# A change to a kernel

A Trainium2 kernel in raw Bass. Each change is traced through the code before it is run; then its result is given, and at the end why.

## The inputs

From the reference program:

~~~python
kernel_name = 'mk_flamingo_gated_d1_seqx_r8_75d11d'
~~~

The reference program's inputs, by name, type and shape:

~~~text
x: float32 [4, 512, 128]
ctx_1024: float32 [4, 77, 128]
mask_BxS2_bk0: bool [4, 77]
g_xattn: float32 [1]
g_ffn: float32 [1]
L0_xattn_W_Q: float32 [128, 128]
L0_xattn_b_Q: float32 [128]
L0_xattn_W_K: float32 [128, 128]
L0_xattn_b_K: float32 [128]
L0_xattn_W_V: float32 [128, 128]
L0_xattn_b_V: float32 [128]
L0_xattn_W_O: float32 [128, 128]
L0_xattn_b_O: float32 [128]
L0_ffn_Wr: float32 [128, 8]
L0_ffn_Wg: float32 [8, 128, 64]
L0_ffn_Wu: float32 [8, 128, 64]
L0_ffn_Wd: float32 [8, 64, 128]
L0_ffn_Sg: float32 [128, 128]
L0_ffn_Su: float32 [128, 128]
L0_ffn_Sd: float32 [128, 128]
L0_ffn_expert_bias: float32 [8]
~~~

## The kernel

This version passes the check below. Parts that the changes do not touch are left out, as marked.

~~~python
from contextlib import ExitStack
import concourse.bass as bass
from concourse import mybir
F32 = mybir.dt.float32
F32R = mybir.dt.float32r
U8 = mybir.dt.uint8
ALU = mybir.AluOpType
ACT = mybir.ActivationFunctionType
AX = mybir.AxisListType
P = 128
B = 4
S = 512
D = 128
NT = S // P
H = 16
DH = D // H
LK = 77
G = 4
HG = H // G
GR = HG * DH
TERMS = 3
KR = TERMS * GR
MR = 2 * H
GK = HG * LK
HALF = 2 * GK
NC = 5
CH = 2 * NC
GS = 436
E = 8
RR = 4 * E
FE = 64
# ... lines 32 to 34 left out
QB = 3
# ... lines 36 to 41 left out
MAXJ = [(0, 6), (6, 12), (12, 16)]
def chunk_rows(c):
    return min(P, HALF - P * c)
def kx_parts(half, c):
    parts = []
    if P * c < GK:
        parts.append((2 * half, 2 * half * GS + P * c))
    if P * c + chunk_rows(c) > GK:
        parts.append((2 * half + 1, 2 * half * GS + P + P * c))
    return parts
STEP = {
# ... lines 53 to 76 stand in the diff
        order += [("mx", b, n) for b, n in max_due(step)]
        for stage in ("mt", "k"):
            order += [(stage, b) for b in due(stage, step)]
        order += [("vr", b, i) for b, i in repeats_due(step)]
        order += [("rt", b) for b in due("rt", step)]
    return order
# ... lines 83 to 86 left out
def build(nc, x, ctx, mask, mask_t, g_att, g_ffn, w_q, b_q, b_qx, w_k, b_k, w_v, b_v, w_o, b_o,
          w_r, w_g, w_u, w_d, s_g, s_u, s_d, e_bias, out):
    with ExitStack() as stack:
# ... lines 90 to 95 left out
        X = sb("X", [P, B, NT, D])
        XR = sb("XR", [P, B, NT, D])
        CTX = sb("CTX", [LK, B, D])
        MASK8 = sb("MASK8", [LK, B, LK], U8); MASKT = sb("MASKT", [LK, B], U8)
        WQ = sb("WQ", [D, D]); WK = sb("WK", [D, D]); WV = sb("WV", [D, D]); WO = sb("WO", [D, D])
        BQ = sb("BQ", [D, 1]); BV = sb("BV", [D, 1]); BO = sb("BO", [P, D])
        BK = sb("BK", [KR, G]); BQX = sb("BQX", [KR, G])
# ... lines 103 to 106 left out
        ID = sb("ID", [P, P])
# ... lines 108 to 113 left out
        SEL = sb("SEL", [LK, 3, LK])
        VER = sb("VER", [P, NC, B])
        BD = sb("BD", [P, NC, H // 2, DH])
        MK = sb("MK", [KR, HG])
        MI = sb("MI", [P, H])
        TILE = sb("TILE", [P, NT])
        SELE0 = sb("SELE0", [P, E])
        SELE = sb("SELE", [P, E, FE], F32R)
# ... lines 122 to 124 left out
        INV = sb("INV", [LK, B, LK]); RV = sb("RV", [LK, B])
        NV = sb("NV", [LK, B]); NV1 = sb("NV1", [LK, B]); RNV = sb("RNV", [LK, B])
        VC = sb("VC", [LK, B]); ALLM = sb("ALLM", [LK, B]); VE = sb("VE", [LK, B])
        AI = sb("AI", [LK, B, 2, LK])
        CTK = sb("CTK", [D, B, LK]); CTV = sb("CTV", [D, B, 3 * LK])
        ST1 = sb("ST1", [P, B, NT, 6]); MV1 = sb("MV1", [P, B, NT, 2])
        VE1 = sb("VE1", [P, B, NT]); RS1 = sb("RS1", [P, B, NT])
# ... lines 132 to 135 left out
        KX = sb("KX", [KR + MR, QB, G * GS], F32R)
        VBD = sb("VBD", [P, QB, NC, 2, P])
        MX = sb("MX", [P, B, NT, H])
# ... lines 139 to 159 left out
        sring = [ps("sring0"), ps("sring1")]
        acc = [ps("acc0"), ps("acc1")]
        pre = ps("pre")
        post = ps("post")
        rw_bank, y_bank = acc[0], [pre, acc[1]]
        d_x = [sem(f"d_x{b}") for b in range(B)]
        d_mask = sem("d_mask"); d_ctx = sem("d_ctx"); d_att = sem("d_att"); d_ffn = sem("d_ffn")
        d_wq = sem("d_wq"); d_wk = sem("d_wk"); d_wv = sem("d_wv"); d_gate = sem("d_gate"); d_bq = sem("d_bq"); d_bq1 = sem("d_bq1")
        d_bk = sem("d_bk")
# ... lines 169 to 172 left out
        const_ready = sem("const_ready")
        xb_ready = sem("xb_ready"); rs1_ready = sem("rs1_ready"); rs2_ready = sem("rs2_ready")
        ex_ready = sem("ex_ready"); wffn_ready = sem("wffn_ready")
        dve = sem("dve")
        prep = sem("prep")
        var1_ready = sem("var1_ready"); xn_ready = sem("xn_ready"); ql_ready = sem("ql_ready")
        ct_ready = sem("ct_ready"); cv_ready = sem("cv_ready"); ks_ready = sem("ks_ready"); ver_ready = sem("ver_ready"); den_ready = sem("den_ready")
        mhl_ready = sem("mhl_ready")
        bias_ready = sem("bias_ready")
        drained = sem("drained")
# ... lines 183 to 186 left out
        wqx_ready = sem("wqx_ready"); q0h_ready = sem("q0h_ready"); q0l_ready = sem("q0l_ready")
        ct_done = sem("ct_done"); q0_done = sem("q0_done")
        tanh_ready = sem("tanh_ready"); ind_ready = sem("ind_ready"); m0_ready = sem("m0_ready")
        xnt_ready = sem("xnt_ready"); qh_ready = sem("qh_ready"); kx_ready = sem("kx_ready")
        exp_ready = sem("exp_ready"); ln_ready = sem("ln_ready"); rd_ready = sem("rd_ready")
        x2h_ready = sem("x2h_ready"); silu_ready = sem("silu_ready")
        filled = sem("filled")
        t1_done = sem("t1_done"); q_done = sem("q_done"); bo_done = sem("bo_done")
        s_done = sem("s_done"); pv_done = sem("pv_done");
# ... lines 196 to 203 stand in the diff
            return ap.rearrange("b (p t) d -> b p t d", t=NT)[b]
        def col(ap):
            return ap.rearrange("(p o) -> p o", o=1)
        def on_all(ap, n):
            return ap.rearrange("(o k) -> o k", o=1).to_broadcast([n, ap.shape[0]])
# ... lines 209 to 217 stand in the diff
            sp.dma_start(X[:, 2], tok(x, 2)).then_inc(d_x[2], 16)
            sp.dma_start(X[:, 3], tok(x, 3)).then_inc(d_x[3], 16)
            def send_q(b):
                if b >= QB:
                    sp.wait_ge(s_done, CH * (b - QB + 1))
                sp.wait_ge(qh_ready, b)
                for term, src in enumerate((QH, QH, QL)):
                    if src is QL:
                        sp.wait_ge(ql_ready, b)
                    for g in range(G):
# ... lines 228 to 230 left out
            def send_max(b):
                if b >= QB:
                    sp.wait_ge(s_done, CH * (b - QB + 1))
                sp.wait_ge(drained, DRAIN[("mt", b)] + 1)
                for t in range(NT):
                    sp.dma_start(QX[KR:KR + MR, b % QB, :, P * t:P * t + P].bitcast(F32),
                                 MT[MR * t:MR * t + MR, b % 2].bitcast(F32).unsqueeze(1).to_broadcast([MR, G, P])).then_inc(d_m[b], 16)
            sp.dma_start(WGU[:, 0, 0:EC * P].rearrange("d (e f) -> d e f", e=E), w_g.rearrange("e d f -> d e f")).then_inc(d_ffn, 16)
            sp.dma_start(WGU[:, 1, 0:EC * P].rearrange("d (e f) -> d e f", e=E), w_u.rearrange("e d f -> d e f")).then_inc(d_ffn, 16)
            sp.dma_start(WGU[:, 0, EC * P:], s_g).then_inc(d_ffn, 16)
            sp.dma_start(WGU[:, 1, EC * P:], s_u).then_inc(d_ffn, 16)
            sp.dma_start(WD[:, 0:EC, :], w_d.rearrange("(c e) f d -> (e f) c d", c=EC)).then_inc(d_ffn, 16)
# ... lines 243 to 250 left out
            for b in range(B - 1):
                sp.wait_ge(out_ready, b + 1)
                sp.dma_start(tok(out, b), OUT[:, b % 2]).then_inc(d_out[b], 16)
            for half in range(2):
                tiles = slice(NT // 2 * half, NT // 2 * (half + 1))
                sp.wait_ge(out_ready, B + half)
                sp.dma_start(tok(out, B - 1)[:, tiles], OUT[:, (B - 1) % 2, tiles]).then_inc(d_out[B - 1], 16)
            for b in range(B):
                sp.wait_ge(d_out[b], 32 if b == B - 1 else 16)
        @block.gpsimd
        def _(pool):
            steps = [0]
            def step(ins):
                steps[0] += 1
                ins.then_inc(pool_step, 1)
                pool.wait_ge(pool_step, steps[0])
            step(pool.memset(ID[:], 0.0))
            pool.affine_select(out=ID[:], in_=ID[:], compare_op=ALU.not_equal, fill=1.0, base=0,
                               pattern=[[-1, P]], channel_multiplier=1).then_inc(const_ready, 1)
# ... lines 270 to 291 stand in the diff
            pool.dma_start(BV[:], col(b_v)).then_inc(d_att, 16)
            pool.dma_start(BO[:], on_all(b_o, P)).then_inc(d_att, 16)
            pool.dma_start(EB[:], on_all(e_bias, P)).then_inc(d_att, 16)
            for e in range(E):
                last = pool.memset(RANK[:, e:e + 1], float(E - e))
# ... lines 297 to 302 stand in the diff
                pool.tensor_tensor(XR[:, b], X[:, b], BIAS[:].unsqueeze(1).to_broadcast([P, NT, D]), ALU.add).then_inc(xb_ready, 1)
            def denominators(b):
                if b == 0:
                    pool.wait_ge(ver_ready, 1)
                if b >= QB:
                    pool.wait_ge(pv_done, CH * (b - QB + 1))
                pool.tensor_tensor(VBD[:, b % QB].rearrange("p c a (t n) -> p c (a t) n", t=2)[:, :, 1:3], BD[:].rearrange("p c h d -> p c (h d)").unsqueeze(2).to_broadcast([P, NC, 2, D // 2]),
                                   VER[:, :, b:b + 1].unsqueeze(3).to_broadcast([P, NC, 2, D // 2]), ALU.mult).then_inc(den_ready, 1)
            pool.wait_ge(d_ffn, 16 * 7)
            pool.tensor_copy(WGUH[:], WGU[:]).then_inc(wffn_ready, 1)
            pool.tensor_copy(WRX[:, 0], WR[:]).then_inc(wffn_ready, 1)
            pool.wait_ge(wffn_ready, 2)
            pool.tensor_tensor(WRX[:, 1], WR[:], WRX[:, 0].bitcast(F32), ALU.subtract).then_inc(wffn_ready, 1)
# ... lines 316 to 334 stand in the diff
                    pool.wait_ge(var2_ready, b + 1)
                    rstd(MV2, VE2, RS2, b, rs2_ready)
                for b in due("pick", now):
                    pool.wait_ge(dm_ready, b + 1)
                    pool.tensor_tensor(EX[:, b], EULER[:], DM[:, b], ALU.pow).then_inc(ex_ready, 1)
# ... lines 340 to 345 stand in the diff
                act.dma_start(BQX[GR * term:GR * term + GR, :], b_qx).then_inc(d_bq, 16)
            def repeated(wx, w):
                return act.activation(wx, w[:].rearrange("p (g r) -> p g r", g=G).unsqueeze(2).to_broadcast([D, G, TERMS, GR]), ACT.Copy)
            act.wait_ge(d_wq, 16)
            repeated(WQX, WQ).then_inc(wqx_ready, 1)
            act.wait_ge(d_wk, 16)
            repeated(WKX[:], WK).then_inc(wqx_ready, 1)
            def xnt(b):
                act.wait_ge(t1_done, b + 1)
                if b == 2:
                    act.wait_ge(q0_done, G)
                if b == 3:
                    act.wait_ge(q_done, 1)
                act.activation(XNT[:, b % 2], pre[:], ACT.Copy).then_inc(xnt_ready, 1)
            def qh(b):
                act.wait_ge(q_done, b)
# ... lines 362 to 375 stand in the diff
                act.activation(QX[0:KR, 0, g], Q0_BANK[g][0:KR, :], ACT.Identity, bias=BQX[:, g:g + 1]).then_inc(q0h_ready, 1)
            def indicator(s):
                act.activation(KX[KR:KR + MR, s].rearrange("p (g c) -> p g c", g=G)[:, :, 0:GK]
                               .rearrange("p g (h k) -> p g h k", h=HG),
                               MI[KR:KR + MR, :].rearrange("p (g h) -> p g h", g=G).unsqueeze(3).to_broadcast([MR, G, HG, LK]),
                               ACT.Copy).then_inc(ind_ready, 1)
            def kx(b, heads=range(HG)):
                act.wait_ge(ks_ready, b + 1)
                if b >= QB:
                    act.wait_ge(s_done, CH * (b - QB + 1))
                for h in heads:
                    act.activation(KX[0:KR, b % QB].rearrange("p (g c) -> p g c", g=G)[:, :, LK * h:LK * h + LK],
                                   KS[:, b % 2].bitcast(F32), ACT.Copy, scale=MK[:, h:h + 1]).then_inc(kx_ready, 1)
            def exp(n):
# ... lines 390 to 393 left out
                act.activation(PROB[0:rows, n % PR], sring[n % 2][0:rows, :], ACT.Exp, scale=DH ** -0.5).then_inc(exp_ready, 1)
            def inverse(b, half):
                n = 2 * b + half
                num, den = (slice(0, 64), slice(64, P)) if half == 0 else (slice(64, P), slice(0, 64))
                act.wait_ge(pv_done, NC * (n + 1))
                act.activation(LD[num], acc[n % 2][den, :], ACT.Ln).then_inc(ln_ready, 1)
                act.wait_ge(ln_ready, n + 1)
                if n >= 2:
                    act.wait_ge(at_ready, n - 1)
                act.activation(RD[num], LD[num], ACT.Exp, scale=-1.0).then_inc(rd_ready, 1)
# ... lines 404 to 435 stand in the diff
                    act.wait_ge(drained, DRAIN[("up", n - 2)] + 1)
                act.activation(SL[:, n % 2], sring[n % 2][:], ACT.Silu).then_inc(silu_ready, 1)
            for now in range(CHUNKS + FFN):
                if now < CHUNKS:
                    exp(now)
                else:
                    silu(now - CHUNKS)
# ... lines 443 to 448 stand in the diff
                    qh(b)
                for b in range(2, B):
                    if 0 <= now - STEP["kx"][b] < HG:
                        kx(b, [now - STEP["kx"][b]])
                for b in due("x2h", now):
                    x2h(b)
        @block.vector
        def _(v):
            steps = [0]
            def step(ins):
                steps[0] += 1
                ins.then_inc(dve, 1)
                v.wait_ge(dve, steps[0])
            def mark(ins):
                steps[0] += 1
                ins.then_inc(dve, 1)
                return steps[0]
# ... lines 466 to 474 left out
            def ln1_stats(b):
                v.wait_ge(d_x[b], 16)
                stats(X, ST1, MV1, b, var1_ready)
            def ln1_apply(b):
                v.wait_ge(rs1_ready, b + 1)
                if b >= 2:
                    v.wait_ge(t1_done, b - 1)
                for t in range(NT):
                    v.tensor_scalar(XN[:, b % 2, t], X[:, b, t], MV1[:, b, t, 0:1], RS1[:, b, t:t + 1],
                                    ALU.subtract, ALU.mult).then_inc(xn_ready, 1)
# ... lines 485 to 490 left out
            def first_queries(g):
                lo = slice(2 * GR, KR)
                v.wait_ge(q0h_ready, g + 1)
                v.scalar_tensor_tensor(QX[lo, 0, g], Q0_BANK[g][lo, :], BQX[lo, g:g + 1], QX[lo, 0, g].bitcast(F32),
                                       ALU.add, ALU.subtract).then_inc(q0l_ready, 1)
# ... lines 496 to 498 left out
            def keys_k(b):
                bank = full(("k", b))
                v.tensor_tensor(KF[:, b % 2], bank[0:KR, 0:GK].rearrange("p (g k) -> p g k", g=G),
                                BK[:].unsqueeze(2).to_broadcast([KR, G, LK]), ALU.add).then_inc(drained, 1)
                v.wait_ge(drained, DRAIN[("k", b)] + 1)
                if b >= 2:
                    v.wait_ge(kx_ready, HG * (b - 1))
                step(v.tensor_copy(KS[:, b % 2], KF[:, b % 2]))
                lo = slice(GR, 2 * GR)
                v.tensor_tensor(KS[lo, b % 2], KF[lo, b % 2], KS[lo, b % 2].bitcast(F32), ALU.subtract).then_inc(ks_ready, 1)
            def keys_vr(b, i):
                bank = full(("vr", b, i))
                first, last = 4 * i, min(4 * i + 4, NC)
                if i == 0 and b >= QB:
                    v.wait_ge(pv_done, CH * (b - QB + 1))
                v.tensor_tensor(VBD[:, b % QB, first:last].rearrange("p c a (t n) -> p c (a t) n", t=2)[:, :, 0:4:3],
                                bank[:, 0:(last - first) * D].rearrange("p (c a n) -> p c a n", a=2, n=D // 2),
                                BD[:, first:last].rearrange("p c h d -> p c (h d)").unsqueeze(2).to_broadcast([P, last - first, 2, D // 2]),
# ... lines 517 to 524 stand in the diff
                hl = MHL[:, b].rearrange("p t g m r -> p (t g) m r")
                step(v.tensor_scalar(hl[:, :, 0, :], mx, -1.0, None, ALU.mult))
                v.scalar_tensor_tensor(hl[:, :, 1, :], mx, -1.0, hl[:, :, 0, :].bitcast(F32), ALU.mult, ALU.subtract).then_inc(mhl_ready, 1)
            def max_rows(b):
                bank = full(("mt", b))
                if b == 3:
                    v.wait_ge(d_m[1], 16 * NT)
                v.tensor_copy(MT[:, b % 2], bank[:, 0:P]).then_inc(drained, 1)
            def first_rows():
                bank = full(("mt", 0))
# ... lines 535 to 538 left out
                last.then_inc(drained, 1)
            def routing_rows(b):
                v.tensor_tensor(RWT[:, b].rearrange("p (t n) -> p t n", t=NT), full(("rt", b))[:, 0:P].unsqueeze(1).to_broadcast([P, NT, P]),
                                TILE[:].unsqueeze(2).to_broadcast([P, NT, P]), ALU.mult).then_inc(drained, 1)
# ... lines 543 to 549 left out
            def last_normalise(part):
                n = 2 * B - 1
                num, den, toks = slice(64, P), slice(0, 64), slice(S // 2 * part, S // 2 * (part + 1))
# ... lines 553 to 590 left out
            def first_pick(b):
                v.wait_ge(lg_ready, b + 1)
                v.wait_ge(const_ready, CONST_RANK)
# ... lines 594 to 599 left out
            def route_weights(b):
# ... lines 601 to 604 left out
                mark(v.tensor_tensor(RA[:, b], OH[:, b, 0], over_experts(W1[:, b]), ALU.mult))
                step(v.tensor_tensor(RB[:, b], OH[:, b, 1], over_experts(W2[:, b]), ALU.mult))
                step(v.tensor_tensor(RW[:, b], RA[:, b], RB[:, b], ALU.add))
                if b == 0:
                    v.wait_ge(const_ready, CONST_RHL)
                step(v.tensor_copy(RHL[:, b, :, 0:E], RW[:, b]))
                v.tensor_tensor(RHL[:, b, :, E:2 * E], RW[:, b], RHL[:, b, :, 0:E].bitcast(F32), ALU.subtract).then_inc(rhl_ready, 1)
            def finish_rows(b):
                v.wait_ge(y_done, b + 1)
                if b >= 2:
# ... lines 615 to 642 stand in the diff
                v.wait_ge(dve, mark_a)
                for b in range(b0, b1):
                    last = v.scalar_tensor_tensor(AI[:, b, 0], INV[:, b], RV[:, b:b + 1], AI[:, b, 0], ALU.mult, ALU.add)
# ... lines 646 to 667 stand in the diff
                bank = full(("up", n))
                if n < HR:
                    v.wait_ge(pv_done, CHUNKS - HR + n + 1)
# ... lines 671 to 675 left out
                if n == FFN - 1:
                    for at in (slice(0, S // 2), slice(S // 2, S)):
                        v.tensor_tensor(HID[:, n % HR, at], SL[:, n % 2, at], bank[:, at], ALU.mult).then_inc(last_hidden, 1)
                elif c == FC - 1:
                    v.tensor_tensor(HID[:, n % HR], SL[:, n % 2], bank[:], ALU.mult).then_inc(drained, 1)
                else:
                    v.wait_ge(rw_done, EC * b + c + 1)
                    v.tensor_tensor(AR[:, n % 2], SL[:, n % 2], rw_bank[:], ALU.mult).then_inc(ar_ready, 1)
                    v.wait_ge(ar_ready, EC * b + c + 1)
                    v.tensor_tensor(HID[:, n % HR], AR[:, n % 2], bank[:], ALU.mult).then_inc(drained, 1)
            for now in range(CHUNKS + FFN):
                if now >= CHUNKS:
                    hidden(now - CHUNKS)
                for half in range(2):
                    for b in due(f"normalise{half}", now):
                        normalise(b, half)
                for part in due("last_normalise", now):
                    last_normalise(part)
                for b, n in max_due(now):
                    maximum(b, n)
                for b in due("split_max", now):
# ... lines 697 to 702 stand in the diff
                    v.tensor_scalar(WOG[:], WO[:], TG[:, 0:1], None, ALU.mult).then_inc(prep, 1)
                    v.tensor_copy(BVB[:], BV[:].to_broadcast([D, P])).then_inc(prep, 1)
                for _ in due("bias", now):
                    v.wait_ge(bo_done, 1)
                    v.scalar_tensor_tensor(BIAS[:], BO[:], TG[:, 0:1], post[:, 0:D], ALU.mult, ALU.add).then_inc(bias_ready, 1)
                for b in due("mt", now):
                    max_rows(b)
                for b in due("k", now):
                    keys_k(b)
# ... lines 712 to 736 left out
            for half in range(2):
                v.wait_ge(y_done, B + half)
                tiles = slice(NT // 2 * half, NT // 2 * (half + 1))
                v.tensor_tensor(OUT[:, (B - 1) % 2, tiles], (y_bank[(B - 1) % 2], post)[half][:].rearrange("p (t d) -> p t d", t=NT)[:, tiles],
                                XR[:, B - 1, tiles], ALU.add).then_inc(out_ready, 1)
        @block.tensor
        def _(pe):
            def drained_bank(use):
                n = DRAIN[use]
# ... lines 746 to 765 stand in the diff
                    at = 2 * LK * (b - 2 * pair)
                    last = pe.matmul(post[:, at:at + 2 * LK], CTX[:, b], AI[:, b].rearrange("p a k -> p (a k)"), start=True, stop=True)
                if pair == 1:
                    for c in range(NC):
                        at = P * c % LK
                        last = pe.matmul(post[:, 4 * LK + B * c:4 * LK + B * c + B], SEL[:].rearrange("p a k -> p (a k)")[:, at:at + P], VE[:],
                                         start=True, stop=True)
                last.then_inc(ct_done, 1)
            def first_queries(g):
# ... lines 775 to 781 stand in the diff
                last.then_inc(filled, 1)
            def keys_vr(b, i):
                bank = drained_bank(("vr", b, i))
                pe.wait_ge(cv_ready, b // 2 + 1)
                for c in range(4 * i, min(4 * i + 4, NC)):
                    at = P * c % LK
                    last = pe.matmul(bank[:, D * (c - 4 * i):D * (c - 4 * i + 1)], CTV[:, b, at:at + P], WV[:], start=True, stop=True)
# ... lines 789 to 796 stand in the diff
                    at = GS * g + LK * (h - HG * g)
                    last = pe.matmul(bank[:, LK * (h - h0):LK * (end - h0)], QX[0:KR, b % QB, g, P * t:P * t + P],
                                     KX[0:KR, b % QB, at:at + LK * (end - h)], start=True, stop=True)
                    h = end
                last.then_inc(filled, 1)
            def max_rows(b):
                bank = drained_bank(("mt", b))
                pe.wait_ge(mhl_ready, b + 1)
                pe.transpose(bank[:, 0:P], MHL[:, b].rearrange("p t g m r -> p (t g m r)").bitcast(F32), ID[:]).then_inc(filled, 1)
# ... lines 806 to 831 left out
            def project(b):
# ... lines 833 to 842 left out
            def logits(b):
# ... lines 844 to 846 left out
                for t in range(NT):
                    toks = slice(P * t, P * t + P)
                    at = 2 * E * t
# ... lines 850 to 852 left out
            def routing_rows(b):
                pe.wait_ge(rhl_ready, b + 1)
                bank = drained_bank(("rt", b))
                pe.transpose(bank[:, 0:P], RHL[:, b].rearrange("p t r -> p (t r)").bitcast(F32), ID[:]).then_inc(filled, 1)
            def split_product(bank, w, c, b, done):
                at = slice(P * c, P * c + P)
# ... lines 859 to 861 left out
            def gate_up(n):
# ... lines 863 to 869 left out
                if c < EC:
# ... lines 871 to 876 left out
                    pe.matmul(rw_bank[:], SELE[:, 2 * c:2 * c + 2].rearrange("p e f -> p (e f)"), RWT[:, b], start=True, stop=True).then_inc(rw_done, 1)
            def down(n):
                b, k = n // FC, n % FC
                b, c = ffn_chunk(n)
                bank = y_bank[b % 2]
                if n < FFN - 1:
                    pe.wait_ge(drained, DRAIN[("up", n)] + 1)
# ... lines 884 to 892 left out
                for t in range(NT):
                    if n == FFN - 1 and t % (NT // 2) == 0:
                        pe.wait_ge(last_hidden, t // (NT // 2) + 1)
                    if b == B - 1 and t == NT // 2:
                        bank = post
                    last = pe.matmul(bank[:, D * t:D * t + D], HID[:, n % HR, P * t:P * t + P], WDG[:, c],
                                     start=(k == 0 and t in first), stop=(k == FC - 1 and t in final), skip_group_check=True)
                    if n == FFN - 1 and t == NT // 2 - 1:
# ... lines 901 to 931 stand in the diff
                    if now % CH == 0:
                        pe.wait_ge(ind_ready, min(now // CH + 1, QB))
                        if now > 0:
# ... lines 935 to 940 left out
                for b, n in max_due(now):
                    if n == 0:
                        pe.wait_ge(kx_ready, HG * (b + 1))
                        pe.wait_ge(d_q[b], 16 * TERMS * G)
# ... lines 945 to 949 left out
                for _ in due("bo", now):
                    pe.wait_ge(prep, PREP_BVB)
                    pe.wait_ge(ver_ready, 1)
                    pe.matmul(post[:, 0:D], BVB[:], WOG[:], start=True, stop=True).then_inc(bo_done, 1)
# ... lines 954 to 996 left out
~~~

## The check

Each version is built for the chip and then run in the instruction-level simulator with its race detector on. The run must end, and the outputs must be finite and agree with the reference within bounds. A version can fail by a data race, a semaphore race, a deadlock, NaN or inf, wrong values, a read of memory that it has not written, or a refusal by the build. The simulator fills memory that was never written with NaN and refuses most reads of bytes that still belong to an earlier tile. The race detector takes semaphore waits and drains, with what follows from them, as order. Queue order serves between TensorE's matmuls and transposes, except in the row-tile case below; on another engine it does not order a compute instruction's write after an earlier compute instruction's read, whatever the distance. It also counts as data races, when nothing orders them, two engines on one PSUM bank and 32-partition quadrant, reads included; two matmuls from different row tiles of one tiling mode into one bank and quadrant; and two Pool instructions in which different Q7 cores both read or both write the same 16 partitions, the cores being counted from each operand's start partition. A wait on an engine's compute instruction covers its earlier compute instructions. Most reads of SBUF or PSUM bytes last written under another tensor's name are refused, padding included.

## Change 1, to the kernel above

~~~diff
--- before.py
+++ after.py
@@ -53,24 +53,26 @@
     "ln1_stats": [None, None, 0, 6], "ln1_apply": [None, None, 1, 8],
     "t1": [None, None, 2, 12], "xnt": [None, None, 1, 12], "q": [None, None, 3, 14],
     "qh": [None, None, 2, 12], "ql": [None, None, 4, 14],
-    "k": [None, None, 4, 14], "kx": [None, None, 4, 14], "vr": [1, 5, 8, 16], "den": [None, None, None, 16],
-    "mx": [None, 0, 9, 20], "split_max": [None, 6, 16, 26], "mt": [None, 7, 17, 27],
+    "k": [None, None, 4, 14], "kx": [None, 0, 4, 14], "vr": [1, 5, 8, 16], "den": [None, None, None, 16],
+    "mx": [None, 1, 9, 20], "split_max": [None, 7, 16, 26], "mt": [None, 8, 17, 27],
     "inverse0": [9, 16, 25, 37], "normalise0": [10, 18, 27, 39], "inverse1": [12, 22, 31, None], "normalise1": [14, 24, 33, None],
     "last_normalise": [41, 42],
     "project": [15, 24, 34, 47], "residual": [15, 25, 35, 47], "ln2": [17, 27, 36, 48], "t2": [18, 28, 39, 49],
     "x2h": [17, 27, 38, 49], "x2l": [18, 28, 39, 49], "logits": [19, 29, 41, 50], "sum": [19, 30, 41, 49], "first_pick": [20, 31, 44, 49], "pick": [22, 32, 45, 50],
     "weights": [24, 34, 46, 52], "rt": [27, 35, 48, 54],
-    "wo": [0], "bo": [1], "bias": [6],
+    "wo": [0], "bo": [1], "bias": [2], "consts": [0],
 }
 def due(stage, step):
     return [b for b, at in enumerate(STEP[stage]) if at == step]
+def max_unit(b, n):
+    return (n % NT, n // NT) if b == 0 else (n // len(MAXJ), n % len(MAXJ))
 def max_due(step):
     return [(b, n) for b in range(B) if STEP["mx"][b] is not None and 0 <= step - STEP["mx"][b] < len(MAX_RUN)
             for n in range(sum(MAX_RUN[:step - STEP["mx"][b]]), sum(MAX_RUN[:step - STEP["mx"][b] + 1]))]
 def repeats_due(step):
     return [(b, i) for b in range(B) for i in range(2) if STEP["vr"][b] + i == step]
 def drain_order():
-    order = [("k", 0), ("k", 1)] + [("mx", 0, n) for n in range(3 * NT)] + [("mt", 0)]
+    order = [("k", 0)] + [("mx", 0, n) for n in range(3 * NT)] + [("mt", 0), ("k", 1)]
     for step in range(CHUNKS + FFN):
         if step >= CHUNKS:
             order.append(("up", step - CHUNKS))
@@ -196,8 +198,9 @@
         o_done = sem("o_done"); t2_done = sem("t2_done"); lg_done = sem("lg_done");
         gate_done = sem("gate_done"); rw_done = sem("rw_done"); y_chunk = sem("y_chunk"); y_done = sem("y_done")
         last_hidden = sem("last_hidden")
-        PREP_MK, PREP_MI, PREP_TILE, PREP_SELE0, PREP_SEL, PREP_SELE, PREP_AI, PREP_AI2, PREP_WO, PREP_BVB = range(1, 11)
-        CONST_ID, CONST_RHL, CONST_PAD, CONST_BD, CONST_RANK = 1, 2, 3, 5, 6
+        PREP_MK, PREP_MI, PREP_AI, PREP_AI1, PREP_SEL, PREP_AI2, PREP_TILE, PREP_SELE0, PREP_SELE, PREP_WO, PREP_BVB = range(1, 12)
+        CT_READY = [1, 2, 3, 3]
+        CONST_ID, CONST_RHL, CONST_PAD, CONST_RANK, CONST_BD = 1, 2, 3, 4, 6
         Q0_BANK = [sring[0], sring[1], acc[0], acc[1]]
         block = stack.enter_context(nc.Block())
         def tok(ap, b):
@@ -209,9 +212,8 @@
         @block.sync
         def _(sp):
             sp.dma_start(X[:, 0], tok(x, 0)).then_inc(d_x[0], 16)
-            sp.dma_start(MASK8[:], mask.rearrange("(o b) k -> o b k", o=1).to_broadcast([LK, B, LK])).then_inc(d_mask, 16)
-            sp.dma_start(MASKT[:], mask_t).then_inc(d_mask, 16)
-            sp.dma_start(CTX[:], ctx.rearrange("b k d -> k b d")).then_inc(d_ctx, 16)
+            for term in range(TERMS):
+                sp.dma_start(BK[GR * term:GR * term + GR, :], b_k).then_inc(d_bk, 16)
             sp.dma_start(X[:, 1], tok(x, 1)).then_inc(d_x[1], 16)
             sp.dma_start(WV[:], w_v).then_inc(d_wv, 16)
             sp.dma_start(BQ[:], col(b_q)).then_inc(d_bq1, 16)
@@ -270,22 +272,13 @@
             step(pool.memset(NEG_HALF[:], -0.5))
             step(pool.memset(EULER[:], 2.718281828459045))
             pool.memset(RHL[:].bitcast(F32), 0.0).then_inc(const_ready, 1)
-            for term in range(TERMS):
-                pool.dma_start(BK[GR * term:GR * term + GR, :], b_k).then_inc(d_bk, 16)
+            pad = KX[:].rearrange("p s (g c) -> p (s g) c", g=G)[:, :, GK:GS]
+            pool.memset(pad.bitcast(F32), 0.0).then_inc(const_ready, 1)
             def rstd(mv, ve, rs, b, ready):
                 step(pool.tensor_scalar(ve[:, b], mv[:, b, :, 1], EPS, None, ALU.add))
                 pool.tensor_tensor(rs[:, b], ve[:, b], NEG_HALF[:], ALU.pow).then_inc(ready, 1)
             pool.wait_ge(var1_ready, 1)
             rstd(MV1, VE1, RS1, 0, rs1_ready)
-            pad = KX[:].rearrange("p s (g c) -> p (s g) c", g=G)[:, :, GK:GS]
-            pool.memset(pad.bitcast(F32), 0.0).then_inc(const_ready, 1)
-            pool.wait_ge(var1_ready, 2)
-            rstd(MV1, VE1, RS1, 1, rs1_ready)
-            step(pool.memset(BD[:], 1.0))
-            step(pool.affine_select(out=BD[:], in_=BD[:], compare_op=ALU.is_ge, fill=0.0, base=0,
-                                    pattern=[[P, NC], [-LK, H // 2], [0, DH]], channel_multiplier=1))
-            pool.affine_select(out=BD[:], in_=BD[:], compare_op=ALU.is_ge, fill=0.0, base=LK - 1,
-                               pattern=[[-P, NC], [LK, H // 2], [0, DH]], channel_multiplier=-1).then_inc(const_ready, 2)
             pool.dma_start(GATES[:, 0:1], on_all(g_att, P)).then_inc(d_gate, 16)
             pool.dma_start(GATES[:, 1:2], on_all(g_ffn, P)).then_inc(d_gate, 16)
             pool.dma_start(WO[:], w_o).then_inc(d_att, 16)
@@ -297,6 +290,13 @@
                 if e < E - 1:
                     step(last)
             last.then_inc(const_ready, 1)
+            step(pool.memset(BD[:], 1.0))
+            step(pool.affine_select(out=BD[:], in_=BD[:], compare_op=ALU.is_ge, fill=0.0, base=0,
+                                    pattern=[[P, NC], [-LK, H // 2], [0, DH]], channel_multiplier=1))
+            pool.affine_select(out=BD[:], in_=BD[:], compare_op=ALU.is_ge, fill=0.0, base=LK - 1,
+                               pattern=[[-P, NC], [LK, H // 2], [0, DH]], channel_multiplier=-1).then_inc(const_ready, 2)
+            pool.wait_ge(var1_ready, 2)
+            rstd(MV1, VE1, RS1, 1, rs1_ready)
             def residual_bias(b):
                 pool.wait_ge(d_x[b], 16)
                 pool.wait_ge(bias_ready, 1)
@@ -316,19 +316,16 @@
             pool.tensor_tensor(WGUL[:], WGU[:], WGUH[:].bitcast(F32), ALU.subtract).then_inc(wffn_ready, 1)
             pool.wait_ge(tanh_ready, 1)
             pool.tensor_scalar(WDG[:], WD[:], TG[:, 1:2], None, ALU.mult).then_inc(wffn_ready, 1)
-            pool.wait_ge(const_ready, CONST_RANK)
-            denominators(0)
+            pool.wait_ge(const_ready, CONST_BD)
+            for b in range(QB):
+                denominators(b)
             pool.wait_ge(var1_ready, 3)
             rstd(MV1, VE1, RS1, 2, rs1_ready)
-            denominators(1)
+            for b in range(B):
+                residual_bias(b)
             pool.wait_ge(var1_ready, 4)
             rstd(MV1, VE1, RS1, 3, rs1_ready)
-            residual_bias(0)
-            denominators(2)
             for now in range(CHUNKS + FFN):
-                for b in due("project", now):
-                    if b + 1 < B:
-                        residual_bias(b + 1)
                 for b in due("den", now):
                     denominators(b)
                 for b in due("residual", now):
@@ -340,6 +337,9 @@
         @block.scalar
         def _(act):
             nc.scalar.preload_act_table_set("natural_log_exp_and_others")
+            act.dma_start(MASK8[:], mask.rearrange("(o b) k -> o b k", o=1).to_broadcast([LK, B, LK])).then_inc(d_mask, 16)
+            act.dma_start(MASKT[:], mask_t).then_inc(d_mask, 16)
+            act.dma_start(CTX[:], ctx.rearrange("b k d -> k b d")).then_inc(d_ctx, 16)
             act.dma_start(WQ[:], w_q).then_inc(d_wq, 16)
             act.dma_start(WK[:], w_k).then_inc(d_wk, 16)
             for term in range(TERMS):
@@ -362,14 +362,19 @@
                 if b >= 3:
                     act.wait_ge(d_q[b - 2], 16 * TERMS * G)
                 act.activation(QH[:, b % 2], pre[:], ACT.Identity, bias=BQ[:]).then_inc(qh_ready, 1)
-            def first_context(pair):
-                act.wait_ge(ct_done, pair + 1)
+            def first_context():
+                act.wait_ge(ct_done, 1)
+                act.activation(CTK[:, 0], post[:, 0:LK], ACT.Copy).then_inc(ct_ready, 1)
+            def context(pair):
+                act.wait_ge(ct_done, pair + 2)
                 pairs = slice(2 * pair, 2 * pair + 2)
                 both = post[:, 0:4 * LK].rearrange("p (b a k) -> p b a k", b=2, a=2)
-                act.activation(CTK[:, pairs], both[:, :, 0], ACT.Copy).then_inc(ct_ready, 1)
                 act.activation(CTV[:, pairs].rearrange("p b (r k) -> p b r k", r=3),
                                both[:, :, 1].unsqueeze(2).to_broadcast([D, 2, 3, LK]), ACT.Copy).then_inc(cv_ready, 1)
-                if pair == 1:
+                if pair == 0:
+                    act.activation(CTK[:, 1], both[:, 1, 0], ACT.Copy).then_inc(ct_ready, 1)
+                else:
+                    act.activation(CTK[:, pairs], both[:, :, 0], ACT.Copy).then_inc(ct_ready, 1)
                     act.activation(VER[:].rearrange("p c b -> p (c b)"), post[:, 4 * LK:4 * LK + NC * B], ACT.Copy).then_inc(ver_ready, 1)
             def first_queries(g):
                 act.wait_ge(q0_done, g + 1)
@@ -404,32 +409,32 @@
             def x2h(b):
                 act.wait_ge(t2_done, b + 1)
                 act.activation(X2H[:, b], post[:], ACT.Copy).then_inc(x2h_ready, 1)
+            first_context()
             xnt(0)
-            first_context(0)
             act.wait_ge(d_bq, 48)
             first_queries(0)
             first_queries(1)
+            kx(0, range(HG // 2))
             first_queries(2)
             first_queries(3)
-            kx(0)
+            context(0)
             xnt(1)
             act.wait_ge(d_bq1, 16)
             qh(1)
-            kx(1)
             act.wait_ge(prep, PREP_MI)
             indicator(0)
-            indicator(1)
-            first_context(1)
             act.wait_ge(d_gate, 32)
             act.activation(TG[:], GATES[:], ACT.Tanh).then_inc(tanh_ready, 1)
             nc.scalar.preload_act_table_set("natural_log_exp_and_others")
-            indicator(2)
+            context(1)
+            indicator(1)
             def first_rows(t):
                 act.wait_ge(filled, DRAIN[("mt", 0)] + 1)
                 act.activation(QX[KR:KR + MR, 0, :, P * t:P * t + P],
                                dring[DRAIN[("mt", 0)] % 2][MR * t:MR * t + MR, 0:P].unsqueeze(1).to_broadcast([MR, G, P]), ACT.Copy).then_inc(m0_ready, 1)
             for t in range(NT // 2):
                 first_rows(t)
+            indicator(2)
             def silu(n):
                 act.wait_ge(gate_done, n + 1)
                 if n >= 2:
@@ -443,6 +448,9 @@
                 for half in range(2):
                     for b in due(f"inverse{half}", now):
                         inverse(b, half)
+                if now in (STEP["kx"][1], STEP["kx"][1] + 1):
+                    at = HG // 2 * (now - STEP["kx"][1])
+                    kx(1, range(at, at + HG // 2))
                 for b in due("xnt", now):
                     xnt(b)
                 for b in due("qh", now):
@@ -517,8 +525,9 @@
                                 ALU.mult).then_inc(drained, 1)
             def maximum(b, n):
                 bank = full(("mx", b, n))
-                h0, h1 = MAXJ[n % 3]
-                v.tensor_reduce(MX[:, b, n // 3, h0:h1], bank[:, 0:(h1 - h0) * LK].rearrange("p (h k) -> p h k", k=LK), AX.X, ALU.max).then_inc(drained, 1)
+                t, j = max_unit(b, n)
+                h0, h1 = MAXJ[j]
+                v.tensor_reduce(MX[:, b, t, h0:h1], bank[:, 0:(h1 - h0) * LK].rearrange("p (h k) -> p h k", k=LK), AX.X, ALU.max).then_inc(drained, 1)
             def split_max(b):
                 v.wait_ge(drained, DRAIN[("mx", b, 3 * NT - 1)] + 1)
                 mx = MX[:, b].rearrange("p t (g r) -> p (t g) r", g=G)
@@ -615,28 +624,11 @@
                     v.wait_ge(d_out[b - 2], 16)
                 bank = y_bank[b % 2]
                 v.tensor_tensor(OUT[:, b % 2].rearrange("p t d -> p (t d)"), bank[:], XR[:, b].rearrange("p t d -> p (t d)"), ALU.add).then_inc(out_ready, 1)
-            v.wait_ge(const_ready, CONST_ID)
-            v.tensor_reduce(MK[:], ID[0:KR, 0:KR].rearrange("p (j h d) -> p h j d", j=TERMS, h=HG), AX.XY, ALU.add).then_inc(prep, 1)
-            v.tensor_reduce(MI[KR:KR + MR].rearrange("p (g h) -> p g h", g=G), ID[KR:KR + MR, KR:KR + MR].rearrange("p (g j h) -> p g h j", g=G, j=2), AX.X, ALU.add).then_inc(prep, 1)
-            v.tensor_reduce(TILE[:], ID[:].rearrange("p (t r) -> p t r", t=NT), AX.X, ALU.add).then_inc(prep, 1)
-            v.tensor_reduce(SELE0[:], ID[:].rearrange("p (t j e) -> p e t j", t=NT, j=4)[:, :, :, 0:2], AX.XY, ALU.add).then_inc(prep, 1)
-            v.tensor_copy(SEL[:], ID[0:LK, 0:LK].unsqueeze(1).to_broadcast([LK, 3, LK])).then_inc(prep, 1)
-            v.wait_ge(prep, PREP_SELE0)
-            v.tensor_copy(SELE[:], SELE0[:].unsqueeze(2).to_broadcast([P, E, FE])).then_inc(prep, 1)
-            ln1_stats(0)
-            v.wait_ge(d_mask, 32)
-            mark(v.tensor_scalar(VC[:], MASKT[:], -1.0, 1.0, ALU.mult, ALU.add))
-            step(v.tensor_copy(INV[:], MASK8[:]))
-            step(v.tensor_reduce(NV[:], INV[:], AX.X, ALU.add))
-            step(v.tensor_scalar(NV1[:], NV[:], -1.0, float(LK), ALU.mult, ALU.add))
-            ln1_apply(0)
-            mark(v.tensor_scalar(ALLM[:], NV1[:], 0.0, None, ALU.is_equal))
-            step(v.tensor_scalar(NV1[:], NV1[:], 1.0, None, ALU.max))
+            def first_keys(h):
+                v.wait_ge(ks_ready, 1)
+                v.tensor_scalar(KX[0:KR, 0].rearrange("p (g c) -> p g c", g=G)[:, :, LK * h:LK * h + LK],
+                                KS[:, 0].bitcast(F32), MK[:, h:h + 1], None, ALU.mult).then_inc(kx_ready, 1)
             ident = ID[0:LK, 0:LK].unsqueeze(1).to_broadcast([LK, B, LK])
-            step(v.reciprocal(RNV[:], NV1[:]))
-            mark(v.tensor_tensor(VE[:], VC[:], ALLM[:], ALU.add))
-            step(v.tensor_tensor(RV[:], RNV[:], VC[:], ALU.mult))
-            mark(v.tensor_tensor(AI[:, :, 1], ident, VE[:].unsqueeze(2).to_broadcast([LK, B, LK]), ALU.mult))
             def mixing(b0, b1):
                 for b in range(b0, b1):
                     mark_a = mark(v.scalar_tensor_tensor(AI[:, b, 0], ID[0:LK, 0:LK], VC[:, b:b + 1], ID[0:LK, 0:LK], ALU.mult, ALU.mult))
@@ -646,22 +638,48 @@
                     if b < b1 - 1:
                         mark(last)
                 last.then_inc(prep, 1)
-            mixing(0, 2)
-            ln1_stats(1)
-            mixing(2, B)
-            first_queries(0)
-            ln1_apply(1)
+            v.wait_ge(const_ready, CONST_ID)
+            v.tensor_reduce(MK[:], ID[0:KR, 0:KR].rearrange("p (j h d) -> p h j d", j=TERMS, h=HG), AX.XY, ALU.add).then_inc(prep, 1)
+            v.tensor_reduce(MI[KR:KR + MR].rearrange("p (g h) -> p g h", g=G), ID[KR:KR + MR, KR:KR + MR].rearrange("p (g j h) -> p g h j", g=G, j=2), AX.X, ALU.add).then_inc(prep, 1)
+            v.wait_ge(d_mask, 32)
+            mark(v.tensor_scalar(VC[:], MASKT[:], -1.0, 1.0, ALU.mult, ALU.add))
+            step(v.tensor_copy(INV[:], MASK8[:]))
+            step(v.tensor_reduce(NV[:], INV[:], AX.X, ALU.add))
+            step(v.tensor_scalar(NV1[:], NV[:], -1.0, float(LK), ALU.mult, ALU.add))
+            ln1_stats(0)
+            mark(v.tensor_scalar(ALLM[:], NV1[:], 0.0, None, ALU.is_equal))
+            step(v.tensor_scalar(NV1[:], NV1[:], 1.0, None, ALU.max))
+            step(v.reciprocal(RNV[:], NV1[:]))
+            mark(v.tensor_tensor(VE[:], VC[:], ALLM[:], ALU.add))
+            step(v.tensor_tensor(RV[:], RNV[:], VC[:], ALU.mult))
+            mixing(0, 1)
+            ln1_apply(0)
+            mark(v.tensor_tensor(AI[:, :, 1], ident, VE[:].unsqueeze(2).to_broadcast([LK, B, LK]), ALU.mult))
             v.wait_ge(d_bk, 48)
             keys_k(0)
-            for g in range(1, G):
-                first_queries(g)
-            keys_k(1)
+            for h in range(HG // 2, HG):
+                first_keys(h)
+            first_queries(0)
+            first_queries(1)
             for n in range(3 * NT):
                 maximum(0, n)
                 if n == 1:
+                    first_queries(2)
+                if n == 3:
+                    mixing(1, 2)
+                    first_queries(3)
+                if n == 4:
+                    ln1_stats(1)
+                if n == 5:
+                    v.tensor_copy(SEL[:], ID[0:LK, 0:LK].unsqueeze(1).to_broadcast([LK, 3, LK])).then_inc(prep, 1)
+                    mixing(2, B)
+                if n == 6:
+                    ln1_apply(1)
+                if n == 10:
                     ql(1)
             split_max(0)
             first_rows()
+            keys_k(1)
             v.wait_ge(const_ready, CONST_BD)
             def hidden(n):
                 b, c = ffn_chunk(n)
@@ -697,6 +715,11 @@
                     split_max(b)
                 for b in due("ql", now):
                     ql(b)
+                for _ in due("consts", now):
+                    v.tensor_reduce(TILE[:], ID[:].rearrange("p (t r) -> p t r", t=NT), AX.X, ALU.add).then_inc(prep, 1)
+                    v.tensor_reduce(SELE0[:], ID[:].rearrange("p (t j e) -> p e t j", t=NT, j=4)[:, :, :, 0:2], AX.XY, ALU.add).then_inc(prep, 1)
+                    v.wait_ge(prep, PREP_SELE0)
+                    v.tensor_copy(SELE[:], SELE0[:].unsqueeze(2).to_broadcast([P, E, FE])).then_inc(prep, 1)
                 for _ in due("wo", now):
                     v.wait_ge(tanh_ready, 1)
                     v.wait_ge(d_att, 64)
@@ -746,20 +769,28 @@
                 if n >= 2:
                     pe.wait_ge(drained, n - 1)
                 return dring[n % 2]
+            def spin(bank, times):
+                for _ in range(times):
+                    pe.matmul(bank[:, 0:P], ID[:], ID[:], start=True, stop=True)
             def t1(b):
-                pe.wait_ge(xn_ready, NT * (b + 1))
                 if b == 1:
                     pe.wait_ge(xnt_ready, 1)
                 if b >= 2:
                     pe.wait_ge(qh_ready, b - 1)
                     pe.wait_ge(ql_ready, b - 1)
                 for t in range(NT):
+                    pe.wait_ge(xn_ready, NT * b + t + 1)
                     last = pe.transpose(pre[:, P * t:P * t + P], XN[:, b % 2, t], ID[:])
                 last.then_inc(t1_done, 1)
             def q(b):
                 pe.wait_ge(xnt_ready, b + 1)
                 pe.matmul(pre[:], WQ[:], XNT[:, b % 2], start=True, stop=True).then_inc(q_done, 1)
+            def first_context():
+                pe.wait_ge(d_ctx, 16)
+                pe.wait_ge(prep, PREP_AI)
+                pe.matmul(post[:, 0:LK], CTX[:, 0], AI[:, 0, 0], start=True, stop=True).then_inc(ct_done, 1)
             def context(pair):
+                pe.wait_ge(ct_ready, pair + 1)
                 if pair > 0:
                     pe.wait_ge(cv_ready, pair)
                 for b in (2 * pair, 2 * pair + 1):
@@ -775,7 +806,7 @@
                 pe.matmul(Q0_BANK[g][0:KR, :], WQX[:, g].rearrange("p j r -> p (j r)"), XNT[:, 0], start=True, stop=True).then_inc(q0_done, 1)
             def keys_k(b):
                 bank = drained_bank(("k", b))
-                pe.wait_ge(ct_ready, b // 2 + 1)
+                pe.wait_ge(ct_ready, CT_READY[b])
                 for g in range(G):
                     last = pe.matmul(bank[0:KR, LK * g:LK * g + LK], WKX[:, g].rearrange("p a r -> p (a r)"), CTK[:, b],
                                      start=True, stop=True)
@@ -789,8 +820,8 @@
                 last.then_inc(filled, 1)
             def maximum(b, n):
                 bank = drained_bank(("mx", b, n))
-                t = n // 3
-                h0, h1 = MAXJ[n % 3]
+                t, j = max_unit(b, n)
+                h0, h1 = MAXJ[j]
                 h = h0
                 while h < h1:
                     g, end = h // HG, min(h1, (h // HG + 1) * HG)
@@ -901,31 +932,38 @@
                         last.then_inc(y_done, 1)
                 last.then_inc(y_done if k == FC - 1 else y_chunk, 1)
             pe.wait_ge(const_ready, CONST_ID)
+            spin(acc[1], 14)
+            first_context()
             t1(0)
-            pe.wait_ge(d_ctx, 16)
-            pe.wait_ge(prep, PREP_AI)
-            context(0)
-            pe.wait_ge(wqx_ready, 1)
-            pe.wait_ge(xnt_ready, 1)
-            first_queries(0)
             pe.wait_ge(wqx_ready, 2)
             keys_k(0)
-            first_queries(1)
-            first_queries(2)
-            first_queries(3)
-            keys_k(1)
-            t1(1)
+            pe.wait_ge(xnt_ready, 1)
+            for g in range(G):
+                first_queries(g)
+            pe.wait_ge(kx_ready, HG)
+            for n in range(3 * NT):
+                if n % NT == 0:
+                    pe.wait_ge(q0l_ready, n // NT + 2)
+                if n in (4, 5, 6, 9, 10):
+                    spin(sring[0], 2)
+                if n == 7:
+                    pe.wait_ge(prep, PREP_AI1)
+                    context(0)
+                if n == 8:
+                    t1(1)
+                if n == 11:
+                    q(1)
+                maximum(0, n)
+            spin(sring[0], 2)
+            max_rows(0)
+            spin(sring[0], 6)
             pe.wait_ge(d_wv, 16)
             pe.wait_ge(prep, PREP_AI2)
             context(1)
-            q(1)
-            pe.wait_ge(kx_ready, HG)
-            pe.wait_ge(q0l_ready, G)
-            for n in range(3 * NT):
-                maximum(0, n)
-            max_rows(0)
+            keys_k(1)
             pe.wait_ge(drained, DRAIN[("mt", 0)] + 1)
             pe.wait_ge(m0_ready, NT // 2)
+            pe.wait_ge(kx_ready, HG)
             pe.wait_ge(const_ready, CONST_PAD)
             for now in range(CHUNKS + FFN + LAG):
                 if now < CHUNKS:
~~~

### Trace

1. The hunks, in order.
 - STEP: `kx[1]` becomes 0, `mx[1]` 1, `split_max[1]` 7, `mt[1]` 8, `bias` 2; `consts` is added. `max_unit` is new. `drain_order` puts ("k",1) after ("mt",0).
 - Constants: PREP_*, CONST_*, CT_READY.
 - Sync queue: MASK8, MASKT and CTX leave, BK arrives.
 - Pool: pad memset earlier, BD after RANK, rstd(1) later, denominators(0..2) and all `residual_bias` before rstd(3).
 - Scalar: three DMAs, `first_context`/`context`, half of kx(0), kx(1) inside the loop, indicators moved.
 - Vector: `maximum` through `max_unit`, `first_keys`, reordered prologue, consts at step 0.
 - Tensor: `spin`, per-tile `xn_ready` waits, `first_context`, new prologue order.

2. Drain numbering. k0=0, mx(0,n)=1..12, mt0=13, k1=14. Tensor fills in the order keys_k(0), maximum 0..11, max_rows(0), keys_k(1). Vector drains keys_k(0), maximum 0..11, first_rows, keys_k(1). The orders agree. `pe.wait_ge(drained, n - 1)` gives 0 for mx n=1 (index 2 waits for 1), 11 for mx n=11 (index 12), and 13 for k1 into dring[0], whose last use was index 12. The wait on index 12 is met.

3. Is dring[1] reused while Scalar's `first_rows(t)` reads mt0 there? Index 14 uses dring[0]. Index 15 comes in the main loop, after `pe.wait_ge(m0_ready, NT // 2)` and the drained wait. Both readers are done. Scalar waits filled ≥ 14, which is 1+12+1. Closed.

4. Prep counts. Vector increments MK 1, MI 2, mixing(0,1) 3, mixing(1,2) 4 (n=3), SEL 5 and mixing(2,B) 6 (n=5), TILE 7, SELE0 8, SELE 9 (step 0, consts printed before wo), WOG 10, BVB 11. They match `range(1, 12)`. Pool's const_ready: ID 1, RHL 2, pad 3, RANK 4, BD +2 = 6. They match too.

5. Context chain. PE `first_context` waits prep 3 and writes post[:,0:LK], giving ct_done 1. Scalar copies CTK[:,0], giving ct_ready 1. At n=7 PE waits prep 4, and `pe.wait_ge(ct_ready, pair + 1)` = 1 frees post; ct_done 2. Scalar context(0) waits 2, writes CTV (cv_ready 1) and CTK[:,1] (ct_ready 2). PE context(1) waits ct_ready 2, cv_ready 1 and prep 6; ct_done 3. Scalar gives cv_ready 2, ct_ready 3, ver_ready 1. CT_READY [1,2,3,3] names exactly these. The later write to post, `bo`, waits ver_ready 1.

6. AI. `first_context` reads AI[:,0,0] while Vector writes `AI[:, :, 1]`: the bytes are disjoint (columns 77..153 of each batch entry). context(0) reads both halves of b=0,1; prep 4 is on a Vector instruction after the AI[:,:,1] write and covers it. mixing(2,B) writes b=2,3 only. In mixing(0,1) RV comes from a `step`; that step's wait also covers the marked VE, and `v.wait_ge(dve, mark_a)` covers the seed.

7. Two engines raise kx_ready. Scalar kx(0, range(2)) gives 2, Vector `first_keys(2)`, `first_keys(3)` give 2. Can `pe.wait_ge(kx_ready, HG)` be met by anything else? The next increments are kx(1) at now=0, behind `act.wait_ge(ks_ready, b + 1)` = 2. ks_ready 2 is raised by Vector's keys_k(1), after both first_keys. So the value 4 needs exactly these four, in whichever order. Heads 0,1 and 2,3 write disjoint columns, and the pad 308..435 is disjoint again. No semaphore race.

8. `first_keys` operands. KS[:,0] and MK were written by Vector, and the Trainium skill (VectorE page) warns that the drain does not make a same-engine read safe, a pointer scalar above all. `v.wait_ge(ks_ready, 1)` is on the last write of KS and covers MK earlier. The scalar `MK[:, h:h + 1]` is [KR,1] fp32, output fp32r in SBUF, all starting at partition 0. Legal.

9. maximum(0,n) now runs over t first. n=0..3 read heads 0..5 (g 0,1), with q0l_ready ≥ 2; n=4..7 read heads 6..11 (g 1,2), with 3; n=8..11 read heads 12..15 (g 3), with 4. Producer and consumer use the same `max_unit`, and all 12 (t,j) pairs occur. QX low rows are covered because Vector waits q0h_ready g+1 before q0l.

10. Spins. `spin(acc[1], 14)` precedes first_queries(3) on TensorE, with K=128 throughout, so queue order serves. spin(sring[0]) starts at n=4; the q0l_ready ≥ 2 wait at n=0 means Scalar and Vector have finished Q0_BANK[0]. The scores that follow are later on the same queue, and nobody reads sring[0] before them. ID is covered by CONST_ID.

11. Deadlock in the prologue. PE n=4 needs q0l 3: Vector first_queries(2) after maximum(0,1), from Scalar's q0h 3. PE n=8 needs q0l 4 and xn_ready 5..8: Vector ln1_stats(1) after n=4, Pool rstd(1) after BD, ln1_apply(1) after n=6. None of it needs a fill beyond n=6. PE n=11 q(1) needs xnt_ready 2: Scalar passes context(0) (ct_done 2 at n=7), then xnt(1) (t1_done 2). Vector ql(1) follows maximum(0,10); its body is left out, but q(1) is issued before maximum(0,11) and waits for nothing from ql, and Scalar qh(1) needs q_done 1 only.

12. Tail of the prologue. max_rows(0) waits on split_max(0), free after ql(1). PE context(1) then lets Scalar past context(1), to first_rows and m0_ready 2. Scalar's tanh needs only the gate DMAs. Pool is never waiting on a step that waits on later Pool work: denominators(0) waits ver_ready, and rstd(2) precedes `residual_bias`.

13. Main loop. PE step 1 issues its scores, then waits kx_ready 8. Scalar does exp(0), kx(1,[0,1]), exp(1), kx(1,[2,3]), all before xnt(2), which needs PE step 2. It resolves. Vector step 2 `bias` waits bo_done from PE step 1, which needs prep 11 from Vector step 0. residual_bias(0..3) waits bias_ready (step 2) before rstd(3), which ln1_apply(3) needs at step 8 only. ln1_apply(2) at step 1 needs rstd(2), which comes before the residual biases. mx(1), split_max(1) and mt(1) shift together by one, so their spacing holds.

14. Banks and reuse. t1(1) writes pre after xnt_ready 1, and q(1) after xnt_ready 2. t1(0) per tile waits xn_ready t+1, and later b wait 4b+t+1, matching four increments per ln1_apply. pad is read only after CONST_PAD. Vector's loop and keys_vr follow CONST_BD = 6; Pool's denominators wait for it as well. BK's three DMAs raise d_bk to 48. TILE is covered by the SELE0 wait. The dropped `wqx_ready, 1` wait is implied by `wqx_ready, 2`.

15. Weighing. No fault was found. The riskiest new access is Vector's `first_keys` write into KX beside Scalar's kx(0), both counted on kx_ready; the `ks_ready` wait of 2 before kx(1) and the full count of 4 at PE close it. Left-out bodies (ql, the sync send loop) remain a small doubt. The forecast is that the version passes.

Verdict before the run: it passes the check (chance of passing: 85 in 100).

### Result

The version passed the check.

## Why change 1 passed

A near version deadlocked:

~~~text
DeadlockException: Deadlock detected!
simulate(): machine quiescent with 9 timeline(s) still parked — deadlock:
  Core 0: PE waits for ACT, ACT waits for PE.
  Core 0: PE is stuck at I-1424 (EventSemaphore, just before kernel.py:829): kx_ready (Sem167) is 6 and must be >= 8. ACT I-312 (Activation, kernel.py:392) would add 1, but comes 2 instructions after I-309, where ACT is stuck; 9 more instructions would add to it.
  Core 0: ACT is stuck at I-309 (EventSemaphore, just before kernel.py:359): t1_done (Sem174) is 2 and must be >= 3. PE I-1456 (Matmult, kernel.py:783) would add 1, but comes 21 instructions after I-1424, where PE is stuck; 1 more instruction would add to it.
[cut]
~~~

From that version to this one:

~~~diff
--- before.py
+++ after.py
@@ -449,11 +449,11 @@
                     for b in due(f"inverse{half}", now):
                         inverse(b, half)
+                if now in (STEP["kx"][1], STEP["kx"][1] + 1):
+                    at = HG // 2 * (now - STEP["kx"][1])
+                    kx(1, range(at, at + HG // 2))
                 for b in due("xnt", now):
                     xnt(b)
                 for b in due("qh", now):
                     qh(b)
-                if now in (STEP["kx"][1], STEP["kx"][1] + 1):
-                    at = HG // 2 * (now - STEP["kx"][1])
-                    kx(1, range(at, at + HG // 2))
                 for b in range(2, B):
                     if 0 <= now - STEP["kx"][b] < HG:
~~~

The easiest place to break is the second half of batch 1's keys, two heads, in Scalar's loop at `now` = 1. The same iteration has `xnt(2)`, since STEP gives `xnt` step 1 for b = 2. The passing version puts `kx(1, range(at, at + HG // 2))` before `for b in due("xnt", now)`.

Counts of kx_ready: 4 from batch 0, 6 after `now` = 0, 8 after `now` = 1. PE at step 1, where `mx[1]` is due, waits `pe.wait_ge(kx_ready, HG * (b + 1))` = 8. `t1(2)` is due only at step 2, and it raises t1_done to 3.

In the near version `xnt(2)` came first. Its `act.wait_ge(t1_done, b + 1)` held ACT at I-309 with t1_done 2 of 3, while PE stood at I-1424 with kx_ready 6 of 8. The missing Activation came 2 instructions after I-309; the missing Matmult came 21 after I-1424. Each waited for the other.

The deciding rule comes from the code: each engine passes its waits in its own program order, so what another engine needs must stand ahead of any wait which that engine meets only after it has got what it needs. With the new order all eight increments precede the t1_done wait, and PE reaches step 2. The message confirms the cycle; the pass is a simulator result only.

On a chip. No chip run of this version is shown, and a pass in the simulator leaves that open.

The trace in hindsight. The forecast was right. Step 13 decided it: it has both halves of `kx(1, ...)` before `xnt(2)` and sees that the latter needs PE's step 2. Step 15 ranks `first_keys` as the riskiest access instead; step 7 closes that one soundly.

Step 2 is false in "gives 0 for mx n=1". That use has index 2, so `n - 1` gives 1, as its own parenthesis says; index 1 has no drained wait.

Step 11 rested on the left-out body of `ql`, and step 13 on the left-out PE calls that place `t1(2)`. The pass settles that neither stops the simulated run, and clears the doubt about the left-out `sync` loop.

To carry over. When work is moved into a step loop shared with waits on another engine, check for each step that the increments the other engine needs in that step stand before any wait which that engine meets only in a later step.
